# A change to a kernel

A Trainium2 kernel in raw Bass. Each change is traced through the code before it is run; then its result is given, and at the end why.

## The inputs

From the reference program:

~~~python
kernel_name = 'mk_gnn_resnorm_d4_gnn_r32_95d23c'
~~~

The reference program's inputs, by name, type and shape:

~~~text
x: float32 [3125, 128]
src: int32 [100000]
dst: int32 [100000]
L0_gnn_W1: float32 [128, 256]
L0_gnn_b1: float32 [128]
L0_gnn_g1: float32 [128]
L0_gnn_be1: float32 [128]
L0_gnn_W2: float32 [128, 128]
L0_gnn_b2: float32 [128]
L0_gnn_g2: float32 [128]
L0_gnn_be2: float32 [128]
L1_gnn_W_fwd: float32 [128, 128]
L1_gnn_b_fwd: float32 [128]
L1_gnn_W_bwd: float32 [128, 128]
L1_gnn_b_bwd: float32 [128]
L2_gnn_Wi: float32 [128, 128]
L2_gnn_bi: float32 [128]
L2_gnn_A: float32 [128, 128]
L2_gnn_Wp: float32 [128, 130]
L3_gnn_Wq: float32 [128, 128]
L3_gnn_bq: float32 [128]
L3_gnn_Wk: float32 [128, 128]
L3_gnn_bk: float32 [128]
L3_gnn_Wv: float32 [128, 128]
L3_gnn_bv: float32 [128]
L3_gnn_Wo: float32 [128, 128]
L3_gnn_bo: float32 [128]
~~~

## The kernel

This version passes the check below. Parts that the changes do not touch are left out, as marked.

~~~python
import concourse.bass as bass
from concourse import mybir
from contextlib import ExitStack
P = 128
N = 3125
NB = -(-N // P)
NP = NB * P
E = 100000
GE = 512
NG = -(-E // GE)
EP = NG * GE
NT = EP // P
# ... lines 13 to 24 left out
CW = 391
NC = -(-N // CW)
VW = NC * CW
BANK = 512
MAX_GROUPS = ((0, 4, 446, 0), (4, 3, 448, 4 * 446))
# ... lines 30 to 35 stand in the diff
HQ = H // QUADS
HW = 32
QK_RUNS = ((0, 3), (3, 2), (5, 1))
KQK = sum(count for _, count in QK_RUNS) * HD
MASKED = -1e30
HALVES = (slice(0, 3 * BANK), slice(3 * BANK, NP))
# ... lines 42 to 52 left out
def gnn(nc, ins, out):
# ... lines 54 to 77 left out
    with ctx:
        def sem(name):
            return ctx.enter_context(nc.semaphore(name))
        at = [-(-nc.sbuf_base // 64) * 64]
        size = {f32: 4, i32: 4, bf16: 2, f16: 2}
        def sb(name, shape, dt):
            n = size[dt]
            for s in shape[1:]:
                n *= s
            t = nc.alloc_sbuf_tensor_at(name, shape, dt, offset=at[0])
            at[0] += -(-n // 64) * 64
            assert at[0] <= nc.sbuf_usable_end, (name, at[0])
            return t
        x = sb("x", [P, NP], f32)
        y = sb("y", [P, NP], f32)
        y_at = at[0] - NP * 4
        z_at = at[0]
        z = sb("z", [P, NP], f32)
        W = {n: sb(n, [P, a.shape[1]], f32) for n, a in ins.items() if n[0] == "W"}
        V = {n: sb(n, [P, 1], f32) for n, a in ins.items() if n[0] == "v"}
# ... lines 98 to 103 stand in the diff
        far = sb("far", [P, 1], f32)
        rstd = sb("rstd", [P, NB], f32)
        tables_at = at[0]
        iota = sb("iota", [P, NP], f16)
        iota_row = sb("iota_row", [P, P], f16)
# ... lines 109 to 125 left out
        vec = sb("vec", [P, 32], f32)
# ... lines 127 to 139 left out
        scale_down = sb("scale_down", [P, 3], i32)
# ... lines 141 to 145 left out
        at[0] = top
        dd = sb("dd", [P, NP], f32)
        dsr = sb("dsr", [P, NP], f32)
        q2 = sb("q2", [P, NP], f32)
        at[0] = base
# ... lines 151 to 165 left out
        at[0] = after_gather
# ... lines 167 to 176 left out
        at[0] = after_gather
        hT = sb("hT", [P, NP], f32)
# ... lines 179 to 182 left out
        at[0] = after_h
# ... lines 184 to 193 left out
        at[0] = base
# ... lines 195 to 198 left out
        at[0] = shared
# ... lines 200 to 202 left out
        at[0] = base
        hp = sb("hp", [P, 2, NP], f16)
        at[0] = after_ring
# ... lines 206 to 208 left out
        at[0] = base
# ... lines 210 to 217 left out
        at[0] = attn
# ... lines 219 to 225 left out
        at[0] = attn
        ex = sb("ex", [P, 4, HQ * CW], f32)
        o_sb = sb("o_sb", [P, CW], f32)
        at[0] = tables_at
        c_full = sb("c_full", [P, 3, SC, CW], f32)
        assert at[0] <= tables_end
        at[0] = z_at
        m_rows = sb("m_rows", [HQ * 3, NP], bf16)
        at[0] = y_at
        pw = sb("pw", [P, 4, HQ * CW], f32)
        assert 4 * HQ * CW <= 2 * NP
        psum = ctx.enter_context(nc.psum_tensor("psum", [P, 8 * BANK], f32))
        def bank(j, n=BANK):
            return psum[:, j * BANK:j * BANK + n]
        done = {e: sem(f"{e}_stages") for e in ("sp", "pool", "act", "dve", "pe")}
        loaded = sem("loaded")
        step = {e: sem(f"{e}_steps") for e in ("act", "dve", "pe", "pool")}
        held = {e: sem(f"{e}_held") for e in ("act", "dve", "pe", "pool", "sp")}
        steps = dict.fromkeys(step, 0)
        passed = dict.fromkeys(done, 0)
        names = ("turn_loaded turn_stored root_asked root_made ln_dve ln_psum ln_sq prep_ready rows_back "
                 "windows_back ab_high ab_taken a_stored over1_ready over_back h1_psum bv_back "
# ... lines 248 to 254 stand in the diff
                 "hT_next s_free s_psum m_parts_ready attn_ready attn_psum out_psum").split()
        S = {n: sem(n) for n in names}
        gathered = [sem(f"gathered{s}") for s in range(8)]
        a_staged = [sem(f"a_staged{s}") for s in range(4)]
        gat_free = [sem(f"gat_free{s}") for s in range(4)]
# ... lines 260 to 301 left out
        def stepped(name, eng, i):
            steps[name] += 1
            i.then_inc(step[name], 1)
            eng.wait_ge(step[name], steps[name])
        def stage_end(name, eng, last):
            if last is None:
                eng.sem_inc(done[name], 1)
            else:
                last.then_inc(done[name], 1)
        def stage_skip(name, eng):
            eng.sem_inc(done[name], 1)
            passed[name] += 1
        def stage_start(name, eng):
            passed[name] += 1
            for e in done:
                eng.wait_ge(done[e], passed[name])
# ... lines 318 to 326 left out
        def root_act(act, to, of, bias):
            n = roots["act"] = roots["act"] + 1
            act.wait_ge(S["root_asked"], n)
            nc.scalar.activation(to, of, ACT.Sqrt, bias=bias).then_inc(S["root_made"], 1)
        def root_dve(dve, to):
            n = roots["dve"] = roots["dve"] + 1
            dve.sem_inc(S["root_asked"], 1)
# ... lines 334 to 370 stand in the diff
            sp.dma_start(x[:, 0:N], ins["xT"]).then_inc(loaded, 16)
            for name in list(W) + list(V):
                sp.dma_start((W if name in W else V)[name][:, :], ins[name]).then_inc(loaded, 16)
            sp.dma_start(src_i[:, :], ins["src_cols"]).then_inc(loaded, 16)
# ... lines 375 to 382 left out
            for a in range(2):
                sp.dma_start(pair_bc[:, a, :],
                             pairs_flat[a:a + 1, :].broadcast_to([NWIN, NPAIR])).then_inc(S["rows_back"], 16)
# ... lines 386 to 446 left out
            sp.dma_start(bv_bc[:, :], ins["v_bv"].rearrange("p o -> o p").broadcast_to([P, P])).then_inc(S["bv_back"], 16)
# ... lines 448 to 501 left out
        def _(pool):
            g = nc.gpsimd
            stepped("pool", pool, g.memset(identf[:, :], 0.0))
            stepped("pool", pool, g.memset(identb[:, :], 0.0))
            for m in (identf, identb):
# ... lines 507 to 509 left out
            for m, sign in ((W["Wp"], 1), (W["WpT"], -1)):
# ... lines 511 to 582 left out
            stepped("pool", pool, g.memset(selh[:, :], 1.0))
            stepped("pool", pool, g.affine_select(out=selh[:, :], in_=selh[:, :], compare_op=ALU.is_ge, fill=0.0,
                                                  base=0, pattern=[[1, P]], channel_multiplier=-HD))
            stepped("pool", pool, g.affine_select(out=selh[:, :], in_=selh[:, :], compare_op=ALU.is_ge, fill=0.0,
                                                  base=HD - 1, pattern=[[-1, P]], channel_multiplier=HD))
            stepped("pool", pool, g.memset(qp[KQK:P, :, :], 1.0))
            stepped("pool", pool, g.memset(vaug[:, :, :, :], 0.0))
# ... lines 590 to 600 left out
        def _(act):
            a = nc.scalar
            act.wait_ge(S["prep_ready"], 1)
            a.activation(y[:, :], z[:, :], ACT.Square, accum_out=ab_norms[:, 0:1])
            a.activation(squares[:, :], W["W1"][:, :], ACT.Square, accum_out=ab_norms[:, 1:2]
                         ).then_inc(S["squares_ready"], 1)
            act.wait_ge(S["squares_psum"], 1)
            a.activation(ab_norms[:, :], bank(5, 2), ACT.Sqrt, scale=float(P)).then_inc(S["norms_ready"], 1)
# ... lines 609 to 619 left out
            for k, (of, n) in enumerate(((weff, P), (W["WiT"], P), (V["v_bi"], 1), (W["Wfb"], 2 * P),
                                             (V["v_g2"], 1), (V["v_be2"], 1))):
                after(act, S["squares_ready"], k and k + 1)
                a.activation(squares[:, 0:n], of[:, 0:n], ACT.Square, accum_out=norms4[:, k:k + 1]
                             ).then_inc(S["squares_ready"], 1)
            act.wait_ge(S["squares_psum"], 2)
            a.activation(norms4[:, :], bank(5, 6), ACT.Sqrt, scale=float(P)).then_inc(S["norms_ready"], 1)
# ... lines 627 to 643 left out
            def store_low(w, q):
# ... lines 645 to 647 left out
                a.activation(over_out[:, :], c_lo[:, q, :], ACT.Square, accum_out=over[:, ds(w, 1)]
# ... lines 649 to 660 left out
            for half in range(2):
                last = a.activation(degs[:, half * HALF:(half + 1) * HALF], bank(6 + half, HALF)[0:4, :], ACT.Copy)
# ... lines 663 to 682 left out
            for k, half in enumerate((y, z)):
# ... lines 684 to 686 left out
            root_act(act, dsr[:, :], dsr[:, :], 0.0)
# ... lines 688 to 693 left out
            def fetch(j, q, s):
# ... lines 695 to 702 left out
                act.dma_start(dst_bc[:, 2 * q + s, :], dst_flat[:, ds((2 * i + s) * UE, UE)].broadcast_to([P, UE])
# ... lines 704 to 708 left out
            act.wait_ge(S["scales_ready"], 1)
            def relu1(i, s):
# ... lines 711 to 713 left out
                a.activation(r1[:, s, :], psum[:, s * UE:(s + 1) * UE], ACT.Relu, scale=vec[:, 4:5],
                             bias=vec[:, 5:6]).then_inc(S["r1_made"], 1)
# ... lines 716 to 736 left out
            a.activation(w2s[:, :], bank(6, P), ACT.Copy)
            for k in range(GE // P):
                last = a.activation(row3[:, k * P:(k + 1) * P], bank(7)[0:3, 0:P], ACT.Copy)
# ... lines 740 to 744 left out
            def relu2(i, s, more=True):
                after(act, S["agg_done"], 2 * i + s - 1)
                act.wait_ge(h2_psum[4], 2 * i + s + 1)
                a.activation(u[:, s, :, 0, :], psum[:, s * UE:(s + 1) * UE].rearrange("p (k f) -> p k f", f=P), ACT.Relu
# ... lines 749 to 751 left out
            def take_sums(i, s):
                first, end, before = unit(act, 2 * i + s)
                with act.Fori(first, end) as b:
                    act.wait_ge(S["agg_added"], before + b)
                    act.wait_ge(S["agg_psum"], before + b + OHD)
                    a.activation(visit_sum[:, :], bank(4, P), ACT.Copy).then_inc(S["agg_taken"], 1)
# ... lines 758 to 773 left out
            def messages(q, width, scales):
                for b in range(NB):
                    act.wait_ge(S["node_psum"], q * NB + b + 1)
                    for m, (to, factor) in enumerate(scales):
                        o = (b % 4) * BANK + m * P
                        last = a.activation(to[:, b * P:(b + 1) * P], psum[:, o:o + P], ACT.Copy,
                                            scale=nd[:, b, factor:factor + 1])
                    last.then_inc(S["node_taken"], 1)
            stage_start("act", act)
            act.wait_ge(S["map_psum"], 2)
            a.activation(nd[:, :, :].rearrange("p b j -> p (b j)"), bank(7, 3 * NB), ACT.Copy
# ... lines 785 to 792 stand in the diff
            act.wait_ge(S["map_psum"], 3)
            a.activation(hT[:, :], psum[:, 0:NP], ACT.Relu, bias=V["v_bi"][:, 0:1]).then_inc(S["map_taken"], 1)
            for k in range(GNN_LAYERS):
                messages(1 + k, P, ((hn, 2),))
                act.wait_ge(S["map_psum"], k + 4)
                a.activation(y[:, :], psum[:, 0:NP], ACT.Relu).then_inc(S["map_taken"], 1)
                for n, half in enumerate(HALVES):
                    act.wait_ge(S["delta_ready"], 2 * k + n + 1)
                    a.activation(z[:, half], z[:, half], ACT.Tanh).then_inc(S["tanh_ready"], 1)
# ... lines 802 to 808 stand in the diff
            act.wait_ge(S["qk_psum"], 2)
            a.activation(z[:, :], psum[:, 0:NP], ACT.Identity, bias=V["v_bk"][:, 0:1]).then_inc(S["qk_scaled"], 1)
            stage_end("act", act, None)
            for quad in range(QUADS):
# ... lines 813 to 815 left out
                with act.Fori(0, NB // RING) as i:
                    for r in range(RING):
                        hold("act", act, mask_loaded[r], 16 * i + 16 + quad * (16 * NB // RING))
                        a.activation(mask[:, r, 0:VW], mask[:, r, 0:VW], ACT.Relu, scale=MASKED, bias=far[:, 0:1]
# ... lines 820 to 827 left out
                def sums_out(j):
                    act.wait_ge(S["pw_free"], j * pairs + (2 + quad * NC) * pairs)
                    after(act, S["o_stored"], 16 * (j + quad * NC))
                    a.activation(o_sb[:, :], bank(6, CW), ACT.Copy).then_inc(S["o_ready"], 1)
# ... lines 832 to 855 left out
        def _(dve):
            v = nc.vector
            def do(i):
                stepped("dve", dve, i)
            def split_col(col):
                do(v.tensor_copy(col_b[:, 0:1], col))
                do(v.tensor_tensor(col_f[:, 4:5], col, col_b[:, 0:1], ALU.subtract))
                do(v.tensor_copy(col_b[:, 1:2], col_f[:, 4:5]))
                do(v.tensor_tensor(col_f[:, 5:6], col_f[:, 4:5], col_b[:, 1:2], ALU.subtract))
                do(v.tensor_copy(col_b[:, 2:3], col_f[:, 5:6]))
                do(v.tensor_copy(col_f[:, 0:3], col_b[:, 0:3]))
            def split(parts, whole, at=slice(0, NP)):
                do(v.tensor_copy(parts[:, 0, at], whole[:, at]))
                do(v.tensor_tensor(whole[:, at], whole[:, at], parts[:, 0, at], ALU.subtract))
                do(v.tensor_copy(parts[:, 1, at], whole[:, at]))
                do(v.tensor_tensor(whole[:, at], whole[:, at], parts[:, 1, at], ALU.subtract))
                do(v.tensor_copy(parts[:, 2, at], whole[:, at]))
            def split_messages(whole, taken):
                for i in range(NB // RING):
                    if taken is not None:
                        dve.wait_ge(S["node_taken"], taken + (i + 1) * RING)
                    at = slice(i * RING * P, (i + 1) * RING * P)
                    do(v.tensor_copy(hp[:, 0, at], whole[:, at]))
                    do(v.tensor_tensor(hp[:, 1, at], whole[:, at], hp[:, 0, at], ALU.subtract))
                    dve.sem_inc(S["h_parts"], 1)
                dve.sem_inc(S["h_parts"], NB // RING)
            do(v.memset(meanf[:, :], 1.0 / P))
# ... lines 883 to 887 left out
            do(v.tensor_scalar(z[:, 0:N], x[:, 0:N], vec[:, 11:12], None, ALU.subtract))
            dve.sem_inc(S["prep_ready"], 1)
            for k, op in enumerate((ALU.min, ALU.max)):
# ... lines 891 to 912 left out
            for b in range(NB):
                dve.wait_ge(S["ab_high"], b + 1)
                o = (b % 4) * BANK
                v.scalar_tensor_tensor(a_parts[:, b, 1, :], psum[:, o:o + P], ab_up[:, 0:1].bitcast(f32),
                                       a_parts[:, b, 0, :], ALU.mult, ALU.subtract)
                last = v.scalar_tensor_tensor(b_parts[:, 1, b * P:(b + 1) * P], psum[:, o + P:o + 2 * P],
                                              ab_up[:, 0:1].bitcast(f32), b_parts[:, 0, b * P:(b + 1) * P],
                                              ALU.mult, ALU.subtract)
# ... lines 921 to 926 stand in the diff
            do(v.tensor_scalar(win[:, 2, :], pair_bc[:, 0, :], nodeid[0:NWIN, 0:1], None, ALU.is_le))
            do(v.tensor_scalar(win[:, 3, :], pair_bc[:, 1, :], nodeid[0:NWIN, 0:1], None, ALU.is_ge))
            do(v.tensor_tensor(win[:, 2, :], win[:, 2, :], win[:, 3, :], ALU.mult))
            do(v.tensor_tensor(win[:, 4, :], win[:, 2, :], win[:, 0, :], ALU.mult))
# ... lines 931 to 938 left out
            def visits(tab, n, start):
                do(v.memset(rowf[:, 0, 0:n], 1.0))
                do(v.tensor_tensor(rowf[:, 1, 0:n], tab[:, 1, :], tab[:, 0, :], ALU.subtract))
                do(v.tensor_tensor_scan(rowf[:, 2, 0:n], rowf[:, 0, 0:n], rowf[:, 1, 0:n], 0.0, ALU.mult, ALU.add))
                do(v.tensor_tensor(rowf[:, 3, 0:n], rowf[:, 2, 0:n], tab[:, 1, :], ALU.subtract))
# ... lines 944 to 951 left out
            do(v.tensor_tensor(weff[:, :], W["Wp"][:, :], W["WpT"][:, :], ALU.add))
            dve.sem_inc(S["weff_ready"], 1)
            dve.wait_ge(S["weff_abs"], 1)
            do(v.tensor_tensor(vec[:, 9:10], vec[:, 9:10], V["v_q"][:, 0:1], ALU.mult))
            do(v.tensor_tensor(vec[:, 9:10], vec[:, 9:10], V["v_r"][:, 0:1], ALU.add))
            do(v.tensor_scalar(wtmp[:, 1, :], identf[:, :], vec[:, 9:10], None, ALU.mult))
# ... lines 958 to 968 left out
            do(v.tensor_scalar(scale_down[:, :], expo[:, :], float(-14 * EXP_ONE), None, ALU.add))
            do(v.tensor_scalar(W["Wfb"][:, :], W["Wfb"][:, :], scale_up[:, 0:1].bitcast(f32), None, ALU.mult))
# ... lines 971 to 975 left out
            def one_hots(w, p, before):
# ... lines 977 to 981 left out
                v.scalar_tensor_tensor(one_dst[:, ds(slot, 1), :, :].rearrange("p o t n -> p (o t) n"),
                                       row_c[:, ds(p * 2, 2)].rearrange("p (t o) -> p t o", o=1).broadcast_to([P, 2, P]),
                                       window_at[:, ds(w, 1)],
                                       iota_row[:, :].rearrange("p (o n) -> p o n", o=1).broadcast_to([P, 2, P]),
                                       ALU.add, ALU.is_equal).then_inc(S["one_ready"], 1)
            def low_counts(w, q):
                dve.wait_ge(S["evicted"], w + 1)
                v.tensor_tensor(c_lo[:, q, :], c_sum[:, q, :], c_hi[:, q, :], ALU.subtract).then_inc(S["lo_made"], 1)
# ... lines 990 to 1011 left out
            v.tensor_scalar(parts_tab[:, 0:1], overrow[:, 0:1], 5.0, None, ALU.add).then_inc(done["dve"], 1)
            def batch_norm(gain, shift, bias, to):
                root_dve(dve, vec[:, 3:4])
                do(v.tensor_tensor(vec[:, to:to + 1], vec[:, 3:4], gain, ALU.mult))
                do(v.tensor_tensor(vec[:, 2:3], vec[:, 2:3], bias, ALU.add))
                do(v.tensor_tensor(vec[:, 2:3], bias, vec[:, 2:3], ALU.subtract))
# ... lines 1018 to 1020 left out
            def weigh(half, degrees, to):
                do(v.tensor_tensor(hT[:, :], half[:, :], degrees[:, :], ALU.mult))
                do(v.tensor_reduce(out=vec[:, to:to + 1], in_=hT[:, :], op=ALU.add, axis=AX.X))
                do(v.tensor_tensor(hT[:, :], hT[:, :], half[:, :], ALU.mult))
                do(v.tensor_reduce(out=vec[:, to + 1:to + 2], in_=hT[:, :], op=ALU.add, axis=AX.X))
            dve.wait_ge(S["deg_psum"], 1)
            do(v.scalar_tensor_tensor(q2[0:WN, :].rearrange("p (w r) -> p w r", r=WN),
                                      bank(7, NWIN)[0:WN, :].rearrange("p (w o) -> p w o", o=1).broadcast_to([WN, NWIN, WN]),
                                      float(P),
                                      identf[0:WN, 0:WN].rearrange("p (o r) -> p o r", o=1).broadcast_to([WN, NWIN, WN]),
# ... lines 1031 to 1034 left out
            do(v.tensor_copy(dsr[:, :], psum[:, 0:NP]))
            dve.sem_inc(S["deg_taken"], 1)
            weigh(y, dsr, 12)
# ... lines 1038 to 1041 left out
            do(v.tensor_scalar(dsr[:, :], dsr[:, :], 1.0, None, ALU.add))
            root_dve(dve, dsr[:, :])
            do(v.tensor_scalar(q2[:, :], dd[:, :], 1.0, None, ALU.max))
            root_dve(dve, q2[:, :])
            do(v.tensor_scalar(hT[:, :], dd[:, :], 0.0, None, ALU.is_gt))
            do(v.tensor_tensor(q2[:, :], q2[:, :], hT[:, :], ALU.mult))
            do(v.tensor_scalar(dd[:, :], dd[:, :], 1.0, None, ALU.add))
            root_dve(dve, dd[:, :])
            do(v.tensor_scalar(hT[:, :], dd[:, :], identf[:, 0:1], None, ALU.mult))
            for j, factor in ((1, dsr), (2, q2)):
                do(v.scalar_tensor_tensor(hT[:, :], factor[:, :], identf[:, j:j + 1], hT[:, :], ALU.mult, ALU.add))
# ... lines 1053 to 1063 left out
            do(v.tensor_tensor(vec[:, 3:4], vec[:, 3:4], vec[:, 17:18], ALU.subtract))
# ... lines 1065 to 1067 left out
            batch_norm(V["v_g1"][:, 0:1], V["v_be1"][:, 0:1], V["v_b1"][:, 0:1], 4)
            do(v.tensor_scalar(vec[:, 4:5], vec[:, 4:5], ab_down[:, 0:1].bitcast(f32), None, ALU.mult))
            dve.sem_inc(S["scales_ready"], 1)
            def count(g, k, s, last=GE):
                dve.wait_ge(h2_psum[3], k + 1)
                for half, n in ((0, GE), (1, last)):
                    i = v.bn_stats(stats[:, ds(2 * g + half, 1), :].rearrange("p o s -> p (o s)"),
                                   bank(4 + 2 * s + half, n))
# ... lines 1076 to 1102 left out
            batch_norm(V["v_g2"][:, 0:1], V["v_be2"][:, 0:1], V["v_b2"][:, 0:1], 6)
            do(v.tensor_copy(dst_h[:, :], dst_c[:, :]))
            do(v.tensor_scalar(vec[:, 6:8], vec[:, 6:8], scale_up[:, 2:3].bitcast(f32), None, ALU.mult))
            do(v.tensor_scalar(w2t[:, :], W["W2"][:, :], vec[:, 6:7], None, ALU.mult))
# ... lines 1107 to 1110 left out
            def low_part(i, s):
                dve.wait_ge(h2_taken[4], 2 * i + s + 1)
                v.scalar_tensor_tensor(u[:, s, :, 1, :], psum[:, s * UE:(s + 1) * UE].rearrange("p (k f) -> p k f", f=P),
                                       0.0, u[:, s, :, 0, :], ALU.max, ALU.subtract).then_inc(S["low_ready"], 1)
            def one_hot_rows(i, s):
# ... lines 1116 to 1118 left out
                with dve.Fori(first, end) as b:
                    dve.wait_ge(S["agg_psum"], before + b)
                    v.tensor_tensor(ohd[:, ds((before + b) & (OHD - 1), 1), :, :].rearrange("p o k d -> p (o k) d"),
                                    iota[:, ds(b * P, P)].rearrange("p (o d) -> p o d", o=1).broadcast_to([P, UE // P, P]),
                                    dst_h[:, ds(g * (UE // P), UE // P)].rearrange("p (k o) -> p k o", o=1
                                                                                   ).broadcast_to([P, UE // P, P]),
                                    ALU.is_equal).then_inc(S["agg_ready"], 1)
            def pass2(i):
                for s in range(2):
                    one_hot_rows(i, s)
            pass2(0)
            with dve.Fori(1, NU // 2) as i:
                pass2(i)
# ... lines 1132 to 1141 stand in the diff
            dve.wait_ge(S["agg_sum"], 1)
            do(v.scalar_tensor_tensor(y[:, :], psum[:, 0:NP], scale_down[:, 0:1].bitcast(f32), dd[:, :],
# ... lines 1144 to 1156 stand in the diff
            for k in range(GNN_LAYERS):
                split_messages(hn, (1 + k) * NB)
                dve.wait_ge(S["agg_sum"], 3 + k)
                for half in HALVES:
                    do(v.scalar_tensor_tensor(z[:, half], psum[:, half], scale_down[:, 1:2].bitcast(f32), q2[:, half],
                                              ALU.mult, ALU.mult))
                    do(v.tensor_tensor(z[:, half], z[:, half], y[:, half], ALU.subtract))
                    dve.sem_inc(S["delta_ready"], 1)
                for n, half in enumerate(HALVES):
# ... lines 1166 to 1173 stand in the diff
            dve.wait_ge(S["qk_scaled"], 1)
            split(parts3, y)
            dve.sem_inc(S["qk_parts_ready"], 1)
            dve.wait_ge(S["qk_scaled"], 2)
            split(parts3k, z)
# ... lines 1179 to 1181 left out
            for b in range(NB):
                dve.wait_ge(S["node_psum"], (1 + GNN_LAYERS) * NB + b + 1)
                last = v.tensor_tensor(vaug[:, b, :, 0:HD], bank(b % 4, P).rearrange("p (h d) -> p h d", h=H),
                                       bv_bc[:, :].rearrange("p (h d) -> p h d", h=H), ALU.add)
                last.then_inc(S["node_taken"], 1)
            dve.wait_ge(S["node_taken"], (2 + GNN_LAYERS) * NB)
            stage_end("dve", dve, None)
            for quad in range(QUADS):
# ... lines 1190 to 1193 left out
                with dve.Fori(0, NB // RING) as i:
                    for r in range(RING):
                        b = i * RING + r
                        hold("dve", dve, S["mask_ready"], b + 1 + quad * NB)
                        for n in range(halves):
# ... lines 1199 to 1201 left out
                            v.tensor_tensor_reduce(
# ... lines 1203 to 1206 left out
                                scale=1.0, scalar=-3e38, op0=ALU.subtract, op1=ALU.max,
# ... lines 1208 to 1215 left out
                for m in range(3):
                    do(v.tensor_copy(mb[:, :, :], mxs[:, :, :]))
                    do(v.tensor_copy(m_parts[:, :, :, m:m + 1].rearrange("p b h o -> p b (h o)"), mb[:, :, :]))
                    if m < 2:
                        do(v.tensor_tensor(mxs[:, :, :], mxs[:, :, :], mb[:, :, :], ALU.subtract))
# ... lines 1221 to 1226 left out
                with dve.Fori(0, NC) as j:
                    for k in range(NB):
# ... lines 1229 to 1234 left out
                        v.scalar_tensor_tensor(
                            pw[:, step_slot(k), :].rearrange("p (h t) -> p h t", h=HQ),
                            ex[:, step_slot(k), :].rearrange("p (h t) -> p h t", h=HQ), -MASKED,
                            c_full[:, w % 3, k % SC:k % SC + 1, :].broadcast_to([P, HQ, CW]),
# ... lines 1239 to 1243 left out
            dve.wait_ge(S["sums_back"], 16 * 2 * H)
            do(v.tensor_scalar(z[0:H, :], z[0:H, :], 0.5, None, ALU.max))
            do(v.reciprocal(z[0:H, :], z[0:H, :]))
            dve.sem_inc(S["attn_ready"], 1)
            dve.wait_ge(S["attn_psum"], 1)
# ... lines 1249 to 1256 stand in the diff
                v.tensor_copy(y[:, b * P:(b + 1) * P], bank(b % 4, P)).then_inc(S["out_sb"], 1)
        @block.tensor
        def _(pe):
            t = nc.tensor
            pe.wait_ge(loaded, 16 * len(ins))
            pe.wait_ge(S["squares_ready"], 1)
            t.matmul(bank(5, 2), meanf[:, :], ab_norms[:, :], start=True, stop=True).then_inc(S["squares_psum"], 1)
            for b in range(NB):
                after(pe, S["ab_taken"], b - 3)
                o = (b % 4) * BANK
                t.matmul(psum[:, o:o + 2 * P], z[:, b * P:(b + 1) * P], W["W1"][:, :],
# ... lines 1268 to 1270 left out
            t.matmul(bank(5, 6), meanf[:, :], norms4[:, :], start=True, stop=True).then_inc(S["squares_psum"], 1)
# ... lines 1272 to 1274 left out
            for half in range(2):
                t.matmul(bank(6 + half, HALF)[0:4, :], zerosb[:, 0:4], zerosb[:, 0:HALF], start=True, stop=True)
            def count_pair(k, p, before, new):
                slot = (before + p) & (PAIRS - 1)
                pe.wait_ge(S["one_ready"], before + p + 1)
                for s in range(2):
                    for half, n in ((0, HALF), (1, HALF + 1)):
                        last = t.matmul(bank(2 * k + half, n), one_dst[:, ds(slot, 1), s, :].rearrange("p o n -> p (o n)"),
# ... lines 1283 to 1286 left out
            def source_degrees(w, q):
                pe.wait_ge(S["lo_made"], w + 1)
                for part in (c_hi, c_lo):
                    for half in range(2):
                        last = t.matmul(bank(6 + half, HALF)[0:4, :], sel4[:, :],
# ... lines 1292 to 1294 left out
            def count_four_pe(i):
                done_pairs = None
                for q in range(4):
# ... lines 1298 to 1306 left out
                    t.matmul(bank(2 * (q % 2), 1), zerosb[:, 0:P], zerosb[:, 0:1], start=False, stop=True,
# ... lines 1308 to 1314 left out
            def aggregate(q, parts, messages=None):
                def chunk(i):
                    if messages is not None:
                        pe.wait_ge(S["h_parts"], i + (1 + messages * (2 * NB // RING)))
                    for r in range(RING):
# ... lines 1320 to 1322 left out
                        for m in range(len(parts)):
                            weights = parts[m][:, ds(first, P)] if len(parts) > 1 else parts[m]
                            for c, w in CHUNKS:
# ... lines 1326 to 1331 left out
            def node_rows(q, features, weights, width, halves=None):
                for b in range(NB):
                    for n, half in enumerate(HALVES):
                        if halves and b * P == half.start:
                            after(pe, halves[0], halves[1] and halves[1] + n - 1)
                    after(pe, S["node_taken"], q * NB + b - 3 if b > 3 else 0)
                    o = (b % 4) * BANK
                    t.matmul(psum[:, o:o + width], features[:, b * P:(b + 1) * P], weights[:, 0:width],
                             start=True, stop=True).then_inc(S["node_psum"], 1)
            def feature_rows(weights, features, ready):
                for c, w in CHUNKS:
                    last = t.matmul(psum[:, c:c + w], weights[:, :], features[:, c:c + w], start=True, stop=True)
                last.then_inc(ready, 1)
            stage_start("pe", pe)
            pe.sem_inc(S["c_used"], RING)
            t.matmul(bank(7, NWIN)[0:WN, :], sel32[:, :], row_counts[:, :], start=True, stop=True
                     ).then_inc(S["deg_psum"], 1)
            for k in range(2):
                after(pe, S["halves_taken"], k)
                feature_rows(W["W1"][:, k * P:(k + 1) * P], z, S["halves_psum"])
            pe.wait_ge(S["halves_taken"], 2)
            steps_pe = pe.value_load(parts_tab[0:1, 0:1], min_val=RING, max_val=2 * RING)
            ends = sorted({c for c, _ in CHUNKS} | {k * SUB for k in range(4)}) + [NP]
            for c, e in zip(ends, ends[1:]):
                k = c // SUB
                last = t.matmul(psum[:, c:e], identf[0:4, k:k + 1].broadcast_to([4, P]),
# ... lines 1358 to 1360 left out
            for c, w in CHUNKS:
                last = t.matmul(psum[:, c:c + w], meanf[0:WN, :], q2[0:WN, c:c + w], start=True, stop=True)
# ... lines 1363 to 1369 left out
            def layer1(j, q, s):
# ... lines 1371 to 1378 left out
                with pe.Fori(first, end) as b:
                    pe.wait_ge(S["visit_ready"], before + b + 1)
                    for m in range(2):
                        for half in range(2):
                            last = t.matmul(bank(2 * s + half), b_parts[:, m, ds(b * P, P)],
# ... lines 1384 to 1387 left out
                t.matmul(bank(2 * s, 1), zerosb[:, 0:P], zerosb[:, 0:1], start=False, stop=True,
                         skip_group_check=True).then_inc(S["h1_psum"], 1)
            def layer2(i, s):
                pe.wait_ge(S["r1_made"], 2 * i + s + 1)
                after(pe, h2_taken[3], 2 * i + s - 1)
                for half in range(2):
                    last = t.matmul(bank(4 + 2 * s + half), W["W2T"][:, :], r1[:, s, half * GE:(half + 1) * GE],
# ... lines 1395 to 1410 left out
            t.transpose(bank(6, P), w2t[:, :], identf[:, :])
            t.transpose(bank(7)[0:3, 0:P], col_f[:, 0:3], identf[:, :]).then_inc(S["map_psum"], 1)
            pe.wait_ge(S["bn2_ready"], 1)
            pe.sem_inc(S["agg_psum"], VISIT0 + OHD - 1)
            def layer2_rows(i, s):
                pe.wait_ge(r1_loaded[s], 16 * i + 16)
                after(pe, S["low_ready"], 2 * i + s - 1)
                for half in range(2):
                    t.matmul(bank(2 * s + half), onesb[0:3, 0:P], row3[:, :], start=True, stop=True)
# ... lines 1420 to 1423 left out
            def sum_edges(i, s):
                first, end, before = unit(pe, 2 * i + s)
                hold("pe", pe, S["low_ready"], 2 * i + s + 1)
                with pe.Fori(first, end) as b:
                    pe.wait_ge(S["agg_taken"], before + b)
                    pe.wait_ge(S["agg_ready"], before + b + 1)
                    for k in range(UE // P):
                        for m in range(2):
                            last = t.matmul(bank(4, P), ohd[:, ds((before + b) & (OHD - 1), 1), k, :].rearrange("p o d -> p (o d)"),
                                            u[:, s, k, m, :], start=(k == 0 and m == 0),
                                            stop=(k == UE // P - 1 and m == 1))
                    last.then_inc(S["agg_psum"], 1)
                t.matmul(bank(6, 1), zerosb[:, 0:P], zerosb[:, 0:1], start=True, stop=True
                         ).then_inc(S["agg_done"], 1)
# ... lines 1438 to 1440 left out
            with pe.Fori(1, NU // 2) as i:
                layer2_rows(i, 0)
                sum_edges(i + -1, 1)
                layer2_rows(i, 1)
# ... lines 1445 to 1453 stand in the diff
            for b in range(NB):
                last = t.matmul(bank(7)[:, 3 * b:3 * b + 3], hT[:, b * P:(b + 1) * P], identf[:, 0:3],
                                start=True, stop=True)
            last.then_inc(S["map_psum"], 1)
            node_rows(0, x, W["Wfb"], 2 * P)
            parts = [hp[:, m, :] for m in range(2)]
            for k, q in enumerate((1, 2)):
                if not k:
                    pe.wait_ge(S["node_taken"], NB)
# ... lines 1463 to 1471 left out
            feature_rows(W["WiT"], x, S["map_psum"])
            pe.wait_ge(S["map_taken"], 1)
            for k in range(GNN_LAYERS):
                node_rows(1 + k, hT, weff, P, (S["hT_next"], 2 * k))
                pe.wait_ge(S["node_taken"], (2 + k) * NB)
                after(pe, S["dve_features"], 3)
                feature_rows(W["WAT"], hT, S["map_psum"])
# ... lines 1479 to 1484 left out
            feature_rows(W["WqT"], x, S["qk_psum"])
            pe.wait_ge(S["qk_scaled"], 1)
            feature_rows(W["WkT"], x, S["qk_psum"])
            pe.wait_ge(S["qk_scaled"], 2)
            node_rows(1 + GNN_LAYERS, x, W["WvT"], P)
            stage_end("pe", pe, None)
            for quad in range(QUADS):
# ... lines 1492 to 1494 left out
                with pe.Fori(0, NB) as b:
                    for n in range(halves):
                        hold("pe", pe, S["s_free"], b * halves + n + 1 + quad * NB * halves)
                        first, count, width, c0 = MAX_GROUPS[n % 2]
                        for c in range(count):
                            last = t.matmul(bank(first + c, width), kp[0:KQK, n // 2, ds(b * P, P)],
# ... lines 1501 to 1503 left out
                        for c in range(SPARE[n % 2]):
                            t.matmul(bank(7, 448), kp[0:KQK, n // 2, 0:P], qp[0:KQK, n // 2, 0:448],
                                     start=True, stop=True)
                pe.wait_ge(S["m_parts_ready"], quad + 1)
                for b in range(NB):
                    last = t.transpose(psum[0:HQ * 3, b * P:(b + 1) * P],
                                       m_parts[:, b, :, :].rearrange("p h m -> p (h m)"), identf[:, :])
# ... lines 1511 to 1517 left out
                def scores(j, n):
                    pe.wait_ge(S["ex_ready"], slot_again(pairs, 3, j, n) + quad * NC * pairs)
                    s0 = (n // 2) * P
                    for e in range(2):
                        hh = (n % 2) * 2 + e
                        last = t.matmul(bank(2 * (n % 3) + e, CW), qp[0:KQK + 3, hh, s0:s0 + P],
# ... lines 1524 to 1551 left out
                weighted(NC - 1, NB - 1)
                stage_end("pe", pe, None)
            stage_start("pe", pe)
            pe.wait_ge(S["attn_ready"], 1)
            for c, w in CHUNKS:
# ... lines 1557 to 1563 stand in the diff
            for b in range(NB):
                after(pe, S["out_sb"], b - 3)
                t.transpose(bank(b % 4, P), x[:, b * P:(b + 1) * P], identf[:, :]).then_inc(S["out_psum"], 1)
_INS = ["x", "src", "dst", "L0_gnn_W1", "L0_gnn_b1", "L0_gnn_g1", "L0_gnn_be1", "L0_gnn_W2", "L0_gnn_b2", "L0_gnn_g2",
        "L0_gnn_be2", "L1_gnn_W_fwd", "L1_gnn_b_fwd", "L1_gnn_W_bwd", "L1_gnn_b_bwd", "L2_gnn_Wi", "L2_gnn_bi",
        "L2_gnn_A", "L2_gnn_Wp", "L3_gnn_Wq", "L3_gnn_bq", "L3_gnn_Wk", "L3_gnn_bk", "L3_gnn_Wv", "L3_gnn_bv",
        "L3_gnn_Wo", "L3_gnn_bo"]
def kernel(**inputs):
# ... lines 1572 to 1584 left out
    laid = {
# ... lines 1586 to 1601 left out
        "WoT": a["L3_gnn_Wo"].T,
# ... lines 1603 to 1608 left out
        "v_bv": a["L3_gnn_bv"].reshape(P, 1), "v_bo": a["L3_gnn_bo"].reshape(P, 1),
# ... lines 1610 to 1612 left out
    for name, array in laid.items():
        array = _np.ascontiguousarray(array)
        arrays[f"in_{name}"] = array
        ins[name] = nc.dram_tensor(f"in_{name}", array.shape, _mybir.dt.from_np(array.dtype), kind="ExternalInput").ap()
# ... lines 1617 to 1620 left out
~~~

## The check

Each version is built for the chip and then run in the instruction-level simulator with its race detector on. The run must end, and the outputs must be finite and agree with the reference within bounds. A version can fail by a data race, a semaphore race, a deadlock, NaN or inf, wrong values, a read of memory that it has not written, or a refusal by the build. The simulator fills memory that was never written with NaN and refuses most reads of bytes that still belong to an earlier tile. The race detector takes semaphore waits and drains, with what follows from them, as order. Queue order serves between TensorE's matmuls and transposes, except in the row-tile case below; on another engine it does not order a compute instruction's write after an earlier compute instruction's read, whatever the distance. It also counts as data races, when nothing orders them, two engines on one PSUM bank and 32-partition quadrant, reads included; two matmuls from different row tiles of one tiling mode into one bank and quadrant; and two Pool instructions in which different Q7 cores both read or both write the same 16 partitions, the cores being counted from each operand's start partition. A wait on an engine's compute instruction covers its earlier compute instructions. Most reads of SBUF or PSUM bytes last written under another tensor's name are refused, padding included.

## Change 1, to the kernel above

~~~diff
--- before.py
+++ after.py
@@ -30,6 +30,7 @@
 SPARE = (2, 6)
 assert 4 * 446 + 3 * 448 == VW
 CHUNKS = [(c, min(BANK, NP - c)) for c in range(0, NP, BANK)]
+NCH = len(CHUNKS)
 H = 8
 HD = P // H
 QUADS = 2
@@ -98,6 +99,7 @@
         identf = sb("identf", [P, P], f32)
         identb = sb("identb", [P, P], bf16)
         meanf = sb("meanf", [P, P], f32)
+        centref = sb("centref", [P, P], f32)
         onesb = sb("onesb", [P, BANK], bf16)
         zerosb = sb("zerosb", [P, BANK], bf16)
         eps1 = sb("eps1", [P, 1], f32)
@@ -248,7 +250,7 @@
                  "qk_parts_ready qk_stored maxima_made m_rows_ready m_rows_stored sums_back out_sb "
                  "out_stored consts_ready row_sb r1_made bn2_ready agg_added agg_taken low_ready sums_turned vaug_ready mask_ready "
                  "pw_ready ab_ready slot_free evicted lo_made deg_used degs_taken  over_ready halves_psum halves_taken "
-                 "scales_ready agg_done agg_psum node_psum node_taken nd_sb gcn_relu "
+                 "scales_ready agg_done agg_psum node_psum node_taken nd_sb gcn_relu gcn_summed "
                  "weff_abs squares_ready squares_psum norms_ready map_psum map_taken delta_ready tanh_ready qk_psum "
                  "qk_scaled m_rows_psum ex_ready pw_free o_stored o_ready pv_taken sc_psum h_parts "
                  "window_done one_ready deg_psum deg_taken visit_free visit_ready dve_features agg_ready agg_sum weff_ready "
@@ -334,37 +336,53 @@
             dve.wait_ge(S["root_made"], n)
             stepped("dve", dve, nc.vector.reciprocal(to, to))
         norms = dict(pe=0, act=0, dve=0)
+        def blocks_of(c):
+            return range(CHUNKS[c][0] // P, (CHUNKS[c][0] + CHUNKS[c][1]) // P)
         def norm_pe(pe):
             n = norms["pe"] = norms["pe"] + 1
-            pe.wait_ge(S["ln_dve"], 3 * n - 2)
-            for c, w in CHUNKS:
-                last = nc.tensor.matmul(psum[:, c:c + w], meanf[:, :], y[:, c:c + w], start=True, stop=True)
-            last.then_inc(S["ln_psum"], 1)
-            pe.wait_ge(S["ln_sq"], n)
-            for b in range(NB):
-                last = nc.tensor.matmul(bank(7)[:, b:b + 1], z[:, b * P:(b + 1) * P], meanf[:, 0:1],
-                                        start=True, stop=True)
-            last.then_inc(S["ln_psum"], 1)
-            pe.wait_ge(S["ln_dve"], 3 * n)
-            for b in range(NB):
-                last = nc.tensor.matmul(psum[:, b * P:(b + 1) * P], rstd[:, b:b + 1].broadcast_to([P, P]), identf[:, :],
-                                        start=True, stop=True)
-            last.then_inc(S["ln_psum"], 1)
+            given, psums, squared = (n - 1) * (2 * NCH + 1), (n - 1) * (2 * NCH + 1), (n - 1) * NCH
+            def variances(c):
+                pe.wait_ge(S["ln_sq"], squared + c + 1)
+                for b in blocks_of(c):
+                    last = nc.tensor.matmul(bank(7)[:, b:b + 1], z[:, b * P:(b + 1) * P], meanf[:, 0:1],
+                                            start=True, stop=True)
+                return last
+            for c, (at, w) in enumerate(CHUNKS):
+                pe.wait_ge(S["ln_dve"], given + c + 1)
+                nc.tensor.matmul(psum[:, at:at + w], centref[:, :], y[:, at:at + w], start=True, stop=True
+                                 ).then_inc(S["ln_psum"], 1)
+                if c >= 2:
+                    variances(c - 2)
+            variances(NCH - 2)
+            variances(NCH - 1).then_inc(S["ln_psum"], 1)
+            pe.wait_ge(S["ln_dve"], given + 2 * NCH + 1)
+            for c in range(NCH):
+                for b in blocks_of(c):
+                    last = nc.tensor.matmul(psum[:, b * P:(b + 1) * P], rstd[:, b:b + 1].broadcast_to([P, P]),
+                                            identf[:, :], start=True, stop=True)
+                last.then_inc(S["ln_psum"], 1)
         def norm_act(act):
             n = norms["act"] = norms["act"] + 1
-            act.wait_ge(S["ln_dve"], 3 * n - 1)
-            nc.scalar.activation(z[:, :], y[:, :], ACT.Square).then_inc(S["ln_sq"], 1)
-            act.wait_ge(S["ln_psum"], 3 * n - 1)
+            given, psums = (n - 1) * (2 * NCH + 1), (n - 1) * (2 * NCH + 1)
+            for c, (at, w) in enumerate(CHUNKS):
+                act.wait_ge(S["ln_dve"], given + NCH + c + 1)
+                nc.scalar.activation(z[:, at:at + w], y[:, at:at + w], ACT.Square).then_inc(S["ln_sq"], 1)
+            act.wait_ge(S["ln_psum"], psums + NCH + 1)
             root_act(act, rstd[:, :], bank(7, NB), eps1[:, 0:1])
-        def norm_dve(dve):
+        def norm_dve(dve, give):
             n = norms["dve"] = norms["dve"] + 1
-            dve.sem_inc(S["ln_dve"], 1)
-            dve.wait_ge(S["ln_psum"], 3 * n - 2)
-            nc.vector.tensor_tensor(y[:, :], y[:, :], psum[:, 0:NP], ALU.subtract).then_inc(S["ln_dve"], 1)
+            psums = (n - 1) * (2 * NCH + 1)
+            for c, (at, w) in enumerate(CHUNKS):
+                give(c, slice(at, at + w)).then_inc(S["ln_dve"], 1)
+            for c, (at, w) in enumerate(CHUNKS):
+                dve.wait_ge(S["ln_psum"], psums + c + 1)
+                nc.vector.tensor_copy(y[:, at:at + w], psum[:, at:at + w]).then_inc(S["ln_dve"], 1)
             root_dve(dve, rstd[:, :])
             dve.sem_inc(S["ln_dve"], 1)
-            dve.wait_ge(S["ln_psum"], 3 * n)
-            nc.vector.tensor_tensor(x[:, :], y[:, :], psum[:, 0:NP], ALU.mult).then_inc(done["dve"], 1)
+            for c, (at, w) in enumerate(CHUNKS):
+                dve.wait_ge(S["ln_psum"], psums + NCH + 2 + c)
+                last = nc.vector.tensor_tensor(x[:, at:at + w], y[:, at:at + w], psum[:, at:at + w], ALU.mult)
+            last.then_inc(done["dve"], 1)
         block = ctx.enter_context(nc.Block())
         @block.sync
         def _(sp):
@@ -785,8 +803,9 @@
                          ).then_inc(S["nd_sb"], 1)
             act.wait_ge(S["nd_sb"], 1)
             messages(0, 2 * P, ((hn, 0), (hT, 1)))
-            act.wait_ge(S["scales_ready"], 2)
-            a.activation(y[:, :], y[:, :], ACT.Relu, bias=vec[:, 8:9]).then_inc(S["gcn_relu"], 1)
+            for c, (at, w) in enumerate(CHUNKS):
+                act.wait_ge(S["gcn_summed"], c + 1)
+                a.activation(y[:, at:at + w], y[:, at:at + w], ACT.Relu, bias=vec[:, 8:9]).then_inc(S["gcn_relu"], 1)
             norm_act(act)
             stage_end("act", act, None)
             stage_start("act", act)
@@ -802,7 +821,7 @@
             norm_act(act)
             stage_end("act", act, None)
             stage_start("act", act)
-            act.wait_ge(S["scales_ready"], 3)
+            act.wait_ge(S["scales_ready"], 2)
             act.wait_ge(S["qk_psum"], 1)
             a.activation(y[:, :], psum[:, 0:NP], ACT.Identity, scale=HD ** -0.5, bias=vec[:, 10:11]
                          ).then_inc(S["qk_scaled"], 1)
@@ -921,6 +940,7 @@
                 last.then_inc(S["ab_taken"], 1)
             dve.wait_ge(S["rows_back"], 128)
             dve.wait_ge(S["consts_ready"], 1)
+            do(v.tensor_tensor(centref[:, :], identf[:, :], meanf[:, :], ALU.subtract))
             do(v.tensor_reduce(out=sel32[:, :], in_=identf[:, :].rearrange("p (d s) -> p d s", s=4), op=ALU.add, axis=AX.X))
             do(v.tensor_reduce(out=sel4f[:, :], in_=identf[:, :].rearrange("p (d s) -> p s d", s=4), op=ALU.add, axis=AX.X))
             do(v.tensor_copy(sel4[:, :], sel4f[:, :]))
@@ -1132,10 +1152,11 @@
             first, end, before = unit(dve, NU - 1)
             dve.wait_ge(S["agg_added"], before + end)
             dve.sem_inc(S["dve_features"], 1)
-            dve.wait_ge(S["sums_turned"], 1)
-            do(v.scalar_tensor_tensor(y[:, :], psum[:, 0:NP], scale_down[:, 2:3].bitcast(f32), x[:, :],
-                                      ALU.mult, ALU.add))
-            norm_dve(dve)
+            def edge_sums(c, at):
+                dve.wait_ge(S["sums_turned"], c + 1)
+                return v.scalar_tensor_tensor(y[:, at], psum[:, at], scale_down[:, 2:3].bitcast(f32), x[:, at],
+                                              ALU.mult, ALU.add)
+            norm_dve(dve, edge_sums)
             stage_start("dve", dve)
             do(v.tensor_tensor(vec[:, 8:9], V["v_bf"][:, 0:1], V["v_bb"][:, 0:1], ALU.add))
             split_messages(hn, 0)
@@ -1144,13 +1165,15 @@
                                       ALU.mult, ALU.mult))
             split_messages(hT, None)
             dve.wait_ge(S["agg_sum"], 2)
-            do(v.scalar_tensor_tensor(z[:, :], psum[:, 0:NP], scale_down[:, 0:1].bitcast(f32), dsr[:, :],
-                                      ALU.mult, ALU.mult))
-            do(v.tensor_tensor(y[:, :], y[:, :], z[:, :], ALU.add))
-            dve.sem_inc(S["scales_ready"], 1)
-            dve.wait_ge(S["gcn_relu"], 1)
-            do(v.tensor_tensor(y[:, :], y[:, :], x[:, :], ALU.add))
-            norm_dve(dve)
+            for at, w in CHUNKS:
+                do(v.scalar_tensor_tensor(z[:, at:at + w], psum[:, at:at + w], scale_down[:, 0:1].bitcast(f32),
+                                          dsr[:, at:at + w], ALU.mult, ALU.mult))
+                v.tensor_tensor(y[:, at:at + w], y[:, at:at + w], z[:, at:at + w], ALU.add
+                                ).then_inc(S["gcn_summed"], 1)
+            def gcn_and_input(c, at):
+                dve.wait_ge(S["gcn_relu"], c + 1)
+                return v.tensor_tensor(y[:, at], y[:, at], x[:, at], ALU.add)
+            norm_dve(dve, gcn_and_input)
             stage_start("dve", dve)
             do(v.tensor_tensor(W["WAT"][:, :], W["WAT"][:, :], W["WA"][:, :], ALU.subtract))
             dve.sem_inc(S["dve_features"], 1)
@@ -1166,8 +1189,9 @@
                     dve.wait_ge(S["tanh_ready"], 2 * k + n + 1)
                     do(v.scalar_tensor_tensor(hT[:, half], z[:, half], 0.0, hT[:, half], ALU.max, ALU.add))
                     dve.sem_inc(S["hT_next"], 1)
-            do(v.tensor_tensor(y[:, :], hT[:, :], x[:, :], ALU.add))
-            norm_dve(dve)
+            def state_and_input(c, at):
+                return v.tensor_tensor(y[:, at], hT[:, at], x[:, at], ALU.add)
+            norm_dve(dve, state_and_input)
             stage_start("dve", dve)
             do(v.tensor_scalar(vec[:, 10:11], V["v_bq"][:, 0:1], HD ** -0.5, None, ALU.mult))
             dve.sem_inc(S["scales_ready"], 1)
@@ -1249,8 +1273,10 @@
             do(v.tensor_tensor(y[:, :], y[:, :], psum[:, 0:NP], ALU.mult))
             dve.sem_inc(S["attn_ready"], 1)
             dve.wait_ge(S["attn_psum"], 2)
-            do(v.scalar_tensor_tensor(y[:, :], psum[:, 0:NP], V["v_bo"][:, 0:1], x[:, :], ALU.add, ALU.add))
-            norm_dve(dve)
+            def attention_and_input(c, at):
+                dve.wait_ge(S["attn_psum"], c + 2)
+                return v.scalar_tensor_tensor(y[:, at], psum[:, at], V["v_bo"][:, 0:1], x[:, at], ALU.add, ALU.add)
+            norm_dve(dve, attention_and_input)
             stage_start("dve", dve)
             for b in range(NB):
                 dve.wait_ge(S["out_psum"], b + 1)
@@ -1445,9 +1471,11 @@
                 sum_edges(i, 0)
             sum_edges(NU // 2 - 1, 1)
             pe.wait_ge(S["dve_features"], 2)
-            for b in range(NB):
-                last = t.matmul(psum[:, b * P:(b + 1) * P], y[:, b * P:(b + 1) * P], identf[:, :], start=True, stop=True)
-            last.then_inc(S["sums_turned"], 1)
+            for c in range(NCH):
+                for b in blocks_of(c):
+                    last = t.matmul(psum[:, b * P:(b + 1) * P], y[:, b * P:(b + 1) * P], identf[:, :],
+                                    start=True, stop=True)
+                last.then_inc(S["sums_turned"], 1)
             norm_pe(pe)
             stage_end("pe", pe, None)
             stage_start("pe", pe)
@@ -1557,7 +1585,9 @@
                 last = t.matmul(psum[:, c:c + w], selh[:, :], z[0:H, c:c + w], start=True, stop=True)
             last.then_inc(S["attn_psum"], 1)
             pe.wait_ge(S["attn_ready"], 2)
-            feature_rows(W["WoT"], y, S["attn_psum"])
+            for c, w in CHUNKS:
+                t.matmul(psum[:, c:c + w], W["WoT"][:, :], y[:, c:c + w], start=True, stop=True
+                         ).then_inc(S["attn_psum"], 1)
             norm_pe(pe)
             stage_end("pe", pe, None)
             stage_start("pe", pe)
~~~

### Trace

1. Hunks in order.
 - `NCH = len(CHUNKS)`: NP = 25*128 = 3200, so the starts are 0, 512, ..., 3072; NCH = 7 and the last width is 128.
 - `centref`: new [P, P] f32, 512 bytes per partition, before `tables_at`.
 - Semaphore `gcn_summed` is added.
 - `norm_pe`, `norm_act` and `norm_dve` go chunkwise over y, z, x, rstd, banks 0 to 7 and `ln_dve`, `ln_psum`, `ln_sq`.
 - ACT's GCN relu goes chunkwise; its `scales_ready` wait for 2 goes, and the later 3 becomes 2.
 - DVE writes `centref`.
 - `edge_sums`, `gcn_and_input`, `state_and_input` and `attention_and_input` become chunked gives.
 - PE increments `sums_turned` and `attn_psum` per chunk.

2. Counts of one norm. `ln_dve`: 7 gives, 7 copies, one `sem_inc`, total 15 = `2 * NCH + 1`. `ln_psum`: 7 centring matmuls, 1 after `variances(6)`, 7 rstd chunks, total 15. `ln_sq`: 7. With n = 1, PE waits for `ln_dve` at 1..7, ACT at 8..14, PE at 15. DVE waits for `ln_psum` at 1..7, ACT at 8, DVE at `psums + NCH + 2 + c` = 9..15. With n = 2 the base is 15, with n = 4 it is 45; `ln_sq` bases are 7 and 21. Every target names the intended increment.

3. Can the order of calls deadlock? PE at c = 2 issues centring 2, then `variances(0)`, needing `ln_sq` 1. ACT's square 0 needs `ln_dve` 8, that is all seven gives plus copy 0. PE has only reached chunk 2 here. The gives wait for `sums_turned`, `gcn_relu` or `attn_psum`, and none of those is raised inside `norm_pe`: PE finishes its turn and WoT loops first, and ACT's relu loop stands before `norm_act`. Copy 0 needs only centring 0. A middle trip, c = 4, needs square 2 and so copy 2 and centring 2, already issued. At the end `variances(5)` and `variances(6)` need centrings 5 and 6, both issued. No cycle.

4. y in a norm. Give c writes y chunk c, PE waits `given + c + 1` and reads it, then DVE waits `psums + c + 1` and overwrites it with `tensor_copy`. Does the second DVE write lack an order against the first? The chain give c, PE wait, `ln_psum`, DVE wait orders both it and the matmul's read. ACT's square c waits for copy c. The final multiply reads y after `ln_dve`, squares, variances, root and `root_made`; `root_dve` waits for the last, so every copy has completed.

5. Can the `sem_inc` on `ln_dve` overtake a copy's increment? It follows `root_dve`, whose `root_made` comes after `ln_psum` 8, hence after `ln_sq` 7 and `ln_dve` 14. The sequencer's increment is therefore number 15 on every schedule. The early `root_asked` does no harm, because ACT also waits for `ln_psum` before reading bank 7.

6. PSUM banks. Centring c writes bank c; the earlier reader is give c in norms 1 and 4, and its completion is awaited. Meanwhile DVE is in bank c+1 or, later, copies from bank c' after `ln_psum` c'+1. PE then writes higher banks or bank 7. `variances` writes columns 0..24 of bank 7, one matmul each with start, so no partial sum is harmed when later starts clear bits. ACT reads it only after increment 8. The rstd phase waits for 15, so copies and the root have left. It fills `blocks_of(c)`: 0..3, a middle 12..15 for c = 3, and 24 for c = 6, each within bank c. DVE's multiply c reads bank c while PE writes bank c+1 or above. The Trainium skill's PSUM page says different banks run clean.

7. x writes in the last loop. `x[:, at:at + w]` was read by give c on the same engine. Does only queue order stand between? The waits of step 4 order them. The seven multiplies touch disjoint columns, and `last.then_inc(done["dve"], 1)` covers the earlier six.

8. Norm 1. PE turns y chunk c into bank c and raises `sums_turned` to c+1; `edge_sums` c waits for that and writes the same y chunk, while later turns read other blocks. Bank c is read by DVE as PE writes c+1. The entry wait `dve_features` 2 stays. Safe in both memories.

9. Norm 2. Under `agg_sum` 2 DVE writes z chunk c with `do`, then adds into y and raises `gcn_summed`. The y it reads came from a `do` as well. ACT waits `gcn_summed` c+1, rectifies in place, raises `gcn_relu` c+1, and the give waits for it. The give's write follows the DVE add through ACT. Removed with the old block: ACT's `scales_ready` 2, which also covered `vec[:, 8:9]`. That cell is written by a `do` at the stage start, before any `gcn_summed`. Square c overwrites z only after copy c, long after the DVE add read it. The PSUM reads of the loop use `do`, and centring c waits for give c, which follows them.

10. `scales_ready`. Increments shown: after BN1, and before QK; the middle one is gone. ACT's first wait is 1, the QK wait is now 2, reached only by the QK increment after the `vec[:, 10:11]` write. Consistent.

11. Norm 3. `state_and_input` reads hT, last written under `do`, and x. Its seven instructions are back to back on disjoint columns, each raising `ln_dve`; the DVE queue is strict FIFO. y's last reader is DVE's subtraction under `do`, and ACT's relu into y precedes that. Both inputs are in SBUF at partition 0, so no quadrant hazard.

12. Norm 4. `attn_psum` is 1 after selh, then 2..8. The kept wait for 2 and c+2 agree: last is 8. WoT chunk c reads y chunk c before its increment, then the give writes it. PE's first WoT matmul waits `attn_ready` 2, after DVE read all PSUM. One PSUM tensor input plus a pointer scalar is legal.

13. `centref`. identf is ready at `consts_ready`, and meanf was written by `do`. The subtraction is under `do`, stages before PE uses it through `ln_dve`. Contents I - 1/128: diagonal 127/128, symmetric, so `centref.T @ y` is y minus the mean, in fp32. Values match the former subtraction up to rounding. Padding columns are handled per column as before.

14. Names: `at` in the norm functions and in the engine bodies is local there, while `sb` keeps the list of `gnn`; printed nested helpers bind their own `at`. Space grows by 512 bytes; the base and the tails of the overlays are left out, so no total can be formed. One more semaphore: the total is not printed in full.

15. Weighing. No printed line yields a race or a miscount. The riskiest new access is DVE's `tensor_copy` over y, closed by `dve.wait_ge(S["ln_psum"], psums + c + 1)`; next is the ACT relu in place, closed by `gcn_summed`. What remains is the unseen space margin. The forecast is that the version passes.

Verdict before the run: it passes the check (chance of passing: 88 in 100).

### Result

The version passed the check. It also gave the right result on a Trainium2 chip.

## Why change 1 passed

A near version failed with a data race:

~~~text
PsumBankConflict: PSUM bank conflict (core 0): Activation READ(psum) and the earlier DVE READ(psum) both use PSUM bank 0, partitions 0-31, and nothing orders them: the earlier instruction is DVE instruction #2404 and engine Activation is only synchronized with DVE instructions through #2397.
Prior Instruction I-7094 : DVE TensorCopy wait:S[ln_psum]>=1 out=[dt.float32@y_50_set:[[3200, 128], [1, 512]]] in=[dt.float32@psum_set:[[4096, 128], [1, 512]]] 
Current Instruction I-3341 : ACT Activation wait:S[ln_psum]>=1 out=[dt.float32@z_51_set:[[3200, 128], [1, 512]]] in=[dt.float32@psum_set:[[4096, 128], [1, 512]], 0, 1, 0] func=ActivationFunctionType.Square  update:S[ln_sq]++1
~~~

From that version to this one:

~~~diff
--- before.py
+++ after.py
@@ -341,5 +341,5 @@
         def norm_pe(pe):
             n = norms["pe"] = norms["pe"] + 1
-            given, psums, squared = (n - 1) * (NCH + 1), (n - 1) * (2 * NCH + 1), (n - 1) * NCH
+            given, psums, squared = (n - 1) * (2 * NCH + 1), (n - 1) * (2 * NCH + 1), (n - 1) * NCH
             def variances(c):
                 pe.wait_ge(S["ln_sq"], squared + c + 1)
@@ -356,5 +356,5 @@
             variances(NCH - 2)
             variances(NCH - 1).then_inc(S["ln_psum"], 1)
-            pe.wait_ge(S["ln_dve"], given + NCH + 1)
+            pe.wait_ge(S["ln_dve"], given + 2 * NCH + 1)
             for c in range(NCH):
                 for b in blocks_of(c):
@@ -364,8 +364,8 @@
         def norm_act(act):
             n = norms["act"] = norms["act"] + 1
-            psums = (n - 1) * (2 * NCH + 1)
+            given, psums = (n - 1) * (2 * NCH + 1), (n - 1) * (2 * NCH + 1)
             for c, (at, w) in enumerate(CHUNKS):
-                act.wait_ge(S["ln_psum"], psums + c + 1)
-                nc.scalar.activation(z[:, at:at + w], psum[:, at:at + w], ACT.Square).then_inc(S["ln_sq"], 1)
+                act.wait_ge(S["ln_dve"], given + NCH + c + 1)
+                nc.scalar.activation(z[:, at:at + w], y[:, at:at + w], ACT.Square).then_inc(S["ln_sq"], 1)
             act.wait_ge(S["ln_psum"], psums + NCH + 1)
             root_act(act, rstd[:, :], bank(7, NB), eps1[:, 0:1])
@@ -377,6 +377,5 @@
             for c, (at, w) in enumerate(CHUNKS):
                 dve.wait_ge(S["ln_psum"], psums + c + 1)
-                copied = nc.vector.tensor_copy(y[:, at:at + w], psum[:, at:at + w])
-            stepped("dve", dve, copied)
+                nc.vector.tensor_copy(y[:, at:at + w], psum[:, at:at + w]).then_inc(S["ln_dve"], 1)
             root_dve(dve, rstd[:, :])
             dve.sem_inc(S["ln_dve"], 1)
~~~

After centring matmul c, two engines need the result. It could most easily have broken if both read PSUM bank c. Here only DVE reads it: `nc.vector.tensor_copy(y[:, at:at + w], psum[:, at:at + w]).then_inc(S["ln_dve"], 1)`. ACT squares the copy in SBUF, after `act.wait_ge(S["ln_dve"], given + NCH + c + 1)`. That wait orders ACT's read of y after DVE's write. ACT's only PSUM read in the norm is of bank 7, after `psums + NCH + 1`.

In the near version ACT squared `psum[:, at:at + w]` under `psums + c + 1`, the very wait of DVE's copy. The message shows both instructions with `wait:S[ln_psum]>=1`, both reading bank 0, and nothing between them. Two reads suffice: the message counts them as a conflict, and the PSUM skill page records ScalarE-read against VectorE-read in one bank and quadrant as a real collision on trn2, with wrong data for colliding readers.

The seven increments of the copies raise the total of `ln_dve` per norm from `NCH + 1` = 8 to `2 * NCH + 1` = 15. PE's base and its wait `given + 2 * NCH + 1` moved with it.

The trace in hindsight. Step 4 decided it, with "ACT's square c waits for copy c", backed by the counts of step 2: targets 8 to 14 for ACT, 15 for PE, and bases 15 and 45 for `ln_dve` in the second and fourth norm. Step 6 places ACT's norm read in bank 7 only, but does not say that a square taken straight from PSUM would collide with DVE's copy. 

Step 13 rests partly on left-out lines for the fill of `identf`, and step 14 leaves the space total and the full count of semaphores open. The pass settles that the build found room for both and that no deadlock arises. The chip gave the right result as well.

To carry over. When a whole-tensor PSUM step is split into chunks handed to two engines, check that they do not both read the same bank and quadrant on one matmul's signal. If one engine instead reads an SBUF copy, recount every wait on the semaphore that the copies now raise.
